# A change to a kernel

A Trainium2 kernel in raw Bass for eight cores. Each change is traced through the code before it is run; then its result is given, and at the end why.

## The inputs

The reference program's inputs, by name, type and shape, before any split over the cores:

~~~text
x: float32 [8, 64, 256]
ctx_768: float32 [8, 1601, 192]
L0_xattn_Wq: float32 [256, 1024]
L0_xattn_Wk: float32 [192, 1024]
L0_xattn_Wv: float32 [192, 1024]
L0_xattn_Wo: float32 [1024, 256]
L0_xattn_bo: float32 [256]
L0_attn_norm_w: float32 [256]
L0_attn_x_proj_w: float32 [144, 256]
L0_attn_dt_proj_w: float32 [256, 16]
L0_attn_dt_proj_b: float32 [256]
L0_attn_A_log: float32 [256, 64]
L0_attn_D: float32 [256]
L0_attn_out_proj_w: float32 [256, 256]
L0_ffn_weight: float32 [256, 256]
L0_ffn_bias: float32 [256]
~~~

## The kernel

This version passes the check below. Parts that the changes do not touch are left out, as marked.

~~~python
from contextlib import ExitStack
import numpy as np
import concourse.bass as bass
import concourse.mybir as mybir
F32 = mybir.dt.float32
F32R = mybir.dt.float32r
I32 = mybir.dt.int32
ALU = mybir.AluOpType
ACT = mybir.ActivationFunctionType
AX = mybir.AxisListType
P = 128
NCORES = 8
NQ, DM = 64, 256
NK, DC = 1601, 192
HEADS, DH = 16, 64
INNER = HEADS * DH
PAIRS = INNER // P
DT = DC - P
STATE, RANK = 64, 16
LN_EPS, RMS_EPS = 1e-5, 1e-6
FP6_MAX, FP6_BLOCK, SCALE_FLOOR = 7.5, 32, 1e-30
ROUND = 1.5 * 2.0 ** 23
KT = -(-NK // P)
KLAST = NK - (KT - 1) * P
NKP = NK + NK % 2
NG = 4
GROUPS = [(-(-KT * g // NG), -(-KT * (g + 1) // NG) - -(-KT * g // NG)) for g in range(NG)]
CHUNKS = [(k * P, min(n * P, NK - k * P)) for k, n in GROUPS]
RH, RW = DC + 2, 2 * DC + 2
PARTS = [(0, 32), (32, 32)]
NP = len(PARTS)
LAST = NP - 1
TILES = HEADS * NQ // P
TILE_PART = [p for p, (_, n) in enumerate(PARTS) for _ in range(HEADS * n // P)]
FIRST_TILE = [HEADS * q0 // P for q0, _ in PARTS]
LAST_TILE = [HEADS * (q0 + n) // P - 1 for q0, n in PARTS]
HEADS_IN = [P // n for _, n in PARTS]
RUNS = []
for part, (_, tokens_in) in enumerate(PARTS):
# ... lines 40 to 43 left out
NS = [512 // n for _, n in PARTS]
SG = [STATE // s for s in NS]
NCH = [2 * s for s in SG]
CH0 = [sum(NCH[:p]) for p in range(NP)]
BC_LOADS = 2
NLAST = PARTS[LAST][1]
K3 = 3 * NLAST
QGROUPS = HEADS // 4
EARLY_Q = -(-HEADS_IN[0] // 4)
Q_BATCHES = [(0, EARLY_Q), (EARLY_Q, EARLY_Q + 1), (EARLY_Q + 1, QGROUPS)]
WARM_UP = 11
PT_BUFS = 4
def tile_groups_needed(t):
    p = TILE_PART[t]
    return -(-HEADS_IN[p] * (t - FIRST_TILE[p] + 1) // 4)
STAGES = {"project": [24], "rc_rep": [24], "b_low": [24], "rs": [25], "dt_bias": [26],
          "dt": [27], "dtx": [27], "dta": [28, 28, 28, 28, 29, 30, 30, 31], "b_diag": [28, 28, 28, 28],
          "dtx_cols": [28], "dtx_low": [28], "decay": [29, 29, 30, 30, 31], "u": [29], "scan": [29]}
POOL_BY_TURNS = [f"{name} {i}" for i in range(4) for name in ("dta", "b_diag")]
TIMETABLE = [(step, k, i, name) for k, (name, at) in enumerate(STAGES.items()) for i, step in enumerate(at)]
TIMETABLE = sorted((step, POOL_BY_TURNS.index(f"{name} {i}") if f"{name} {i}" in POOL_BY_TURNS else -1 if k < 7 else 99, k, i, name)
                   for step, k, i, name in TIMETABLE)
WDT_STEP, XB_STEP = 13, 9
LATE_QK = {4 + k: EARLY_Q + 1 + k for k in range(QGROUPS - EARLY_Q - 1)}
WO_STEPS, OP_STEP = (6, 9), 14
FWQ_STEPS = [step for step in range(7, 4 * TILES) if step % 4 != 2]
def at_step(step):
    return [(0, name, i) for when, _, _, i, name in TIMETABLE if when == step]
def misc_turns():
    turns = []
    for step in range(4 * TILES):
        t, c = step // 4, step % 4
        if t >= 2 and c == 2:
            turns.append(("o", t - 2))
        if t >= 2 and c == 3:
            turns += [("ao", t - 2), ("out", t - 2)]
        for name, when in (("wdt", WDT_STEP), ("xb", XB_STEP), ("project", STAGES["project"][0])):
            if step == when:
                turns.append((name, 0))
    return turns + [("o", TILES - 2), ("ao", TILES - 2), ("out", TILES - 2), ("out", TILES - 1)]
MISC_TURNS = misc_turns()
def dta_on_act(p, i):
    return p == LAST and i in (6, 7)
def dta_on_pool(p, i):
    return not dta_on_act(p, i)
def gate_on_dve(p, i):
    return p == LAST and i >= 4
def chunks_done(where, p, i, yes):
    n = sum(where(pp, ii) == yes for pp in range(p) for ii in range(NCH[pp]))
    return n + sum(where(p, ii) == yes for ii in range(i + 1))
def key_rows(kt):
    return P if kt < KT - 1 else KLAST
def build_program():
    nc = bass.Bass("TRN2", target_bir_lowering=False)
    def din(name, shape):
        return nc.dram_tensor(name, shape, F32, kind="ExternalInput").ap()
    x_d = din("x", [NQ, DM])
    ctx_d, ctxT_d = din("ctx", [NK, DC]), din("ctxT", [P + 2 * DT, NK])
    wq_d, wk_d = din("wq", [QGROUPS, P, 2, 256]), din("wk", [QGROUPS, P, 2, 256])
    wv_d, wo_d = din("wv", [DC, INNER]), din("wo", [P, PAIRS, DM])
# ... lines 104 to 107 left out
    out_d = nc.dram_tensor("out", [NQ, DM], F32, kind="ExternalOutput").ap()
    bc_scratch = nc.dram_tensor("bc_scratch", [P * NQ], F32, kind="Internal").ap()
    es = ExitStack()
    def sb(name, shape, dt=F32):
        return es.enter_context(nc.sbuf_tensor(name, shape, dt))
    def sem(name):
        return es.enter_context(nc.semaphore(name))
    ident, one_c, eps_c = sb("ident", [P, P]), sb("one_c", [P, 1]), sb("eps_c", [P, 1])
    mean_mat, fold = sb("mean_mat", [P, P]), sb("fold", [P, P])
    same_token = sb("same_token", [K3, NLAST])
    exp_bits = sb("exp_bits", [P, 1], I32)
    wv_a, wv_b = sb("wv_a", [P, INNER]), sb("wv_b", [DT, INNER])
    wo, wo_sum, wo_mean = sb("wo_s", [P, PAIRS, DM]), sb("wo_sum", [P, PAIRS]), sb("wo_mean", [P, PAIRS])
    opT, opc, op_mean = sb("opT_s", [P, 2, DM]), sb("op_centered", [P, 2, DM]), sb("op_mean", [P, 2])
    xpT, WdtT, wdT = (sb(n, s) for n, s in (("xpT_s", [P, 2, 2 * STATE]), ("WdtT", [P, 2, DM]), ("wdT", [P, 2, DM])))
    negA, cols = sb("negA", [P, 2, STATE]), sb("cols_s", [P, 6])
    norm_c, dtb_c, D_c = cols[:, 0:2], cols[:, 2:4], cols[:, 4:6]
    bias_r, bo_r = sb("bias_r", [NQ, DM]), sb("bo_r", [NQ, DM])
    fw = sb("fw", [P, 2 * DM])
    fw_scale, fw_inv = sb("fw_scale", [P, 2 * DM // FP6_BLOCK]), sb("fw_inv", [P, 2 * DM // FP6_BLOCK])
    x0, xT0 = sb("x0", [NQ, DM]), sb("xT0", [P, 2, NQ])
    xb, xbT = sb("xb", [NQ, DM]), sb("xbT", [P, 2, NQ])
    xbc = x0
    qpH, qpL = sb("qpH", [P, 2, HEADS * NQ], F32R), sb("qpL", [P, 2, HEADS * NQ], F32R)
    ct = sb("ct", [P, 3 * NKP], F32R)
    ctH, ctL, ctT = (ct[:, NKP * k:NKP * (k + 1)] for k in range(3))
    rows = sb("rows", [P, KT, RW], F32R)
    cmax, nmax = sb("cmax", [P, 2, NG]), sb("nmax", [P, 2])
    prob = sb("prob", [P, NK])
    ptH = [sb(f"ptH{i}", [P, 4, P], F32R) for i in range(PT_BUFS)]
    ptL = [sb(f"ptL{i}", [P, 4, P], F32R) for i in range(PT_BUFS)]
    oraw = sb("oraw", [P, RW])
    rinv, olow, osb = sb("rinv", [P, 1]), sb("olow", [P, DC]), sb("osb", [P, DC])
    oT = sb("oT", [P, 2, P])
    ao = sb("ao", [P, PAIRS, NQ])
    NMAX = max(n for _, n in PARTS)
    rc, yT = sb("rc", [P, 2, NQ]), sb("yT", [P, 2, NQ])
    sq, ve = sb("sq", [P, 2, NMAX]), sb("ve", [P, 2, NMAX])
    rlog, rguess, rnew = (sb(n, [P, 2, NMAX]) for n in ("rlog", "rguess", "rnew"))
    per_part = [(f"_part{p}", n) for p, (_, n) in enumerate(PARTS)]
    rs = [sb("rs" + i, [P, 2, n]) for i, n in per_part]
    bc = [sb("bc" + i, [P, n]) for i, n in per_part]
    zdt0 = sb("zdt_part0", [P, 2, PARTS[0][1]])
    sp = [sb("sp" + i, [P, 2, n]) for i, n in per_part]
    dt_ = [sb("dt" + i, [P, 2, n]) for i, n in per_part]
    xw0 = sb("xw_part0", [P, 2, PARTS[0][1]])
    wsq0 = sb("wsq_part0", [P, PARTS[0][1]])
    xD = [sb("xD" + i, [P, 2, n]) for i, n in per_part]
    rms0 = sb("rms_part0", [P, PARTS[0][1]])
    decay_buf = [sb(f"decay{p}", [P, 2 * STATE * n]) for p, (_, n) in enumerate(PARTS)]
    state_buf = [sb(f"state{p}", [P, 2 * STATE * n]) for p, (_, n) in enumerate(PARTS)]
    bcr_buf = sb("bcr", [P, 2 * STATE * NMAX])
    def scan_view(bufs, p):
        return bufs[p][:].rearrange("p (h s q) -> p h s q", h=2, s=STATE)
# ... lines 162 to 176 left out
    HW = DM // 2
# ... lines 178 to 187 left out
    wk = decay_buf[1][:, 0:2048].rearrange("p (j m c) -> p j m c", j=QGROUPS, m=2)
    ctA, ctB = state_buf[0][:, 0:NK], state_buf[1][:, 0:NK]
    raw = bcr_buf[:, 0:KT * DC].rearrange("p (k d) -> p k d", k=KT)
    qd = bcr_buf[:, KT * DC:KT * DC + INNER].rearrange("p (m c) -> p m c", m=PAIRS)
    xp_dt, dtwT = (bcr_buf[0:RANK, KT * DC + INNER + DM * k:KT * DC + INNER + DM * k + DM] for k in range(2))
    fw_tmp = [decay_buf[1][:, 2048 + 2 * DM * i:2048 + 2 * DM * (i + 1)] for i in range(4)]
    bank = [es.enter_context(nc.psum_tensor(f"bank{i}", [P, 512], F32)) for i in range(8)]
    o_bank, misc = bank[6], bank[7]
    Q_BANK, QP_BANK = [bank[4], bank[5], bank[4]], [bank[6 + j % 2] for j in range(QGROUPS)]
    bc_ps = [(bank[6] if p == LAST else misc)[:, 0:n] for p, (_, n) in enumerate(PARTS)]
    z_ps = [(bank[2] if p == LAST else misc)[:, n:3 * n].rearrange("p (h q) -> p h q", h=2) for p, (_, n) in enumerate(PARTS)]
    ms_ps = [misc[:, 3 * n:4 * n] for _, n in PARTS]
    bT_ps = [bank[5][0:K3, 0:STATE] if p == LAST else misc[0:K3, P:P + STATE] for p in range(NP)]
    dtxT_ps = [(bank[2] if p == LAST else misc)[0:K3, 2 * P:4 * P] for p in range(NP)]
    def ps_pair(b, k):
        return b[:, P + 2 * NLAST * k:P + 2 * NLAST * (k + 1)].rearrange("p (h q) -> p h q", h=2)
    rguess1, zabs1 = (ps_pair(misc, k) for k in range(2))
    xw1, xD1 = (ps_pair(bank[0], k) for k in range(2))
    red_ps = [[bank[2 * h][:, 0:256] if p == LAST else bank[1][:, 256 * h:256 * h + 256] for h in range(2)] for p in range(NP)]
    fw_ps, c_ps, out_ps, var_ps, fT_ps = bank[4], bank[4], bank[5], bank[6], bank[1]
    mean_ps = bank[3][0:NQ, 0:1]
    U_BANKS = 5
    u_ps = [[misc, bank[0]] + [bank[3] if i % 2 or i == 2 else bank[6] for i in range(2, NCH[0])],
            [(misc, bank[6], bank[3], bank[4], bank[5])[i % U_BANKS] for i in range(NCH[LAST])]]
    s_x, s_xb, s_vec = sem("x_loaded"), sem("residual_loaded"), sem("vectors_loaded")
    s_wq = [sem(f"wq_loaded{j}") for j in range(QGROUPS)]
    s_wk = [sem(f"wk_loaded{j}") for j in range(QGROUPS)]
    s_ct = [sem(f"ctx_columns_loaded{c}") for c in range(NG)]
    s_raw = [sem(f"ctx_rows_loaded{g}") for g in range(NG)]
    s_wv, s_wo, s_small, s_fw = (sem(n) for n in ("wv_loaded", "wo_loaded", "small_weights_loaded", "ffn_weight_loaded"))
    s_id0, s_ident, s_const, s_cleared = sem("ident_cleared"), sem("ident_ready"), sem("constants_ready"), sem("constants_cleared")
    s_ve, s_guess, s_x0 = sem("x_variance"), sem("x_rsqrt_guess"), sem("x_normalized")
    s_x0T, s_xT0 = sem("x_transposed"), sem("x_columns_ready")
    s_q, s_qdA, s_qdD = sem("q_summed"), sem("q_low_placed"), sem("q_high_placed")
    s_qp, s_qpH, s_qpL = sem("qprime_summed"), sem("qprime_high"), sem("qprime_low")
    s_ctH, s_ctL, s_ctTh, s_ctT = sem("ctx_high"), sem("ctx_low"), sem("ctx_tail_high"), sem("ctx_tail")
    s_rowH, s_rowL = sem("rows_high"), sem("rows_low")
    s_wdt_mm = sem("dt_weight_summed")
    s_expA, s_negA = sem("exp_a_log"), sem("neg_a")
    s_fwq, s_fwT, s_wdT = sem("ffn_weight_steps"), sem("ffn_weight_transposed"), sem("ffn_weight_ready")
    s_wmean, s_woc, s_opc = sem("weight_means"), sem("wo_centered_ready"), sem("out_proj_centered_ready")
    s_xbc, s_xbt = sem("residual_centered"), sem("residual_transposed")
    s_scores, s_nmax, s_exp = sem("scores_summed"), sem("negmax"), sem("exp_done")
    s_pt, s_ptH, s_ptL = sem("prob_transposed"), sem("prob_high"), sem("prob_low")
    s_pv, s_oraw, s_norm, s_o = sem("pv_summed"), sem("pv_copied"), sem("normalize_steps"), sem("o_normalized")
    s_oT, s_ao = sem("o_transposed"), sem("ao_summed")
    s_misc, s_last_oT, s_last_ao = sem("misc_bank_read"), sem("last_oT_copied"), sem("last_ao_copied")
    s_op, s_sq, s_bcp, s_ms, s_zp, s_var, s_var1, s_rsq = (sem(n) for n in (
        "out_projected", "squared", "bc_projected", "mean_square", "dt_projected", "variances", "rms_variance", "rsqrt_guess"))
    s_bc, s_bcst, s_sp = (sem(n) for n in (
        "bc_ready", "bc_stored", "softplus_log"))
    s_z, s_xD, s_dt, s_dtx = ([sem(f"{n}_part{p}") for p in range(NP)] for n in ("dt_folded", "skip_ready", "dt_ready", "dt_x_ready"))
    s_cr = [[sem(f"c_loaded{p}_{k}") for k in range(BC_LOADS)] for p in range(NP)]
    s_decay0 = sem("first_decays_cleared")
    s_dtaP, s_dA, s_dAx = sem("dta_ready_pool"), sem("decay_ready"), sem("state_decay_ready")
    s_rc3 = sem("residual_repeated")
    s_bT, s_bH, s_bL = sem("b_transposed"), sem("b_high"), sem("b_low")
    s_bd, s_xwA = sem("b_spread"), sem("scaled_residual_ready")
    s_dxT, s_dxH, s_dxL = sem("dtx_transposed"), sem("dtx_high"), sem("dtx_low")
    s_seed0, s_seed1, s_seed, s_u = sem("seed_exponent"), sem("seed_decay"), sem("seed_ready"), sem("u_summed")
    s_scan = [sem(f"scan_done_part{p}") for p in range(NP)]
    s_gP, s_gD = sem("gated_pool"), sem("gated_dve")
# ... lines 250 to 255 left out
    def wait(eng, s, value):
        if value > 0:
            eng.wait_ge(s, value)
    def linker(eng, s):
        count = [0]
        def mark(ins):
            count[0] += 1
            ins.then_inc(s, 1)
        def sync():
            eng.wait_ge(s, count[0])
        def sync_but(n):
            eng.wait_ge(s, count[0] - n)
        def link(ins):
            mark(ins)
            sync()
        return mark, sync, link, sync_but
    def chunk(p, i):
        h, g = i // SG[p], i % SG[p]
        return h, g, slice(g * NS[p], (g + 1) * NS[p])
    def tokens(p):
        return slice(PARTS[p][0], PARTS[p][0] + PARTS[p][1])
    def dta_done(p, i):
        return s_dtaP, chunks_done(dta_on_pool, p, i, True)
    def gate_done(p, i):
        on = gate_on_dve(p, i)
        return (s_gD if on else s_gP), chunks_done(gate_on_dve, p, i, on)
    def pt_of(t, g):
        return bank[4 + g % 2] if t < TILES - 1 or g < 2 else bank[g - 2]
    def oT_of(t):
        return misc if t < TILES - 1 else bank[4]
    def o_of(t):
        return o_bank if t < TILES - 1 else bank[2]
    def ao_of(t):
        return misc if t < TILES - 1 else bank[5]
    act_states = [NS[LAST] * i + k for i in range(NCH[LAST]) if dta_on_act(LAST, i) for k in range(NS[LAST])]
    ACT_STATES = [act_states[3 * i:3 * i + 3] if i < 5 else act_states[15:] for i in range(6)]
    def decay_done(p, i):
        if dta_on_act(p, i):
            return s_dAx, act_states.index(NS[p] * i + NS[p] - 1) + 1
        return s_dA, sum(not dta_on_act(pp, ii) for pp in range(p + 1) for ii in range(NCH[pp] if pp < p else i + 1))
    def misc_turn(name, k):
        return MISC_TURNS.index((name, k))
    def qprime_columns(q, j, run):
        p0, count, n = run
        c0 = HEADS * PARTS[p0][0]
        return q[:, :, c0:c0 + HEADS * n * count].rearrange("p k (r c) -> p k r c", r=count)[:, :, :, 4 * n * j:4 * n * (j + 1)]
    def qprime_bank(j, run):
        p0, count, n = run
        c0 = 4 * PARTS[p0][0]
        return QP_BANK[j][:].rearrange("p (k c) -> p k c", k=2)[:, :, c0:c0 + 4 * n * count].rearrange(
            "p k (r c) -> p k r c", r=count)
    def dta(eng, p, i):
        h, g, s = chunk(p, i)
        n = PARTS[p][1] - 1
        return eng.tensor_tensor(dA[p][:, h, s, 1:], dt_[p][:, h, 1:].unsqueeze(1).broadcast_to([P, NS[p], n]),
                                 negA[:, h, s].unsqueeze(2).broadcast_to([P, NS[p], n]), ALU.mult)
    def b_spread(eng, p, g):
        s = slice(g * NS[p], (g + 1) * NS[p])
        return eng.tensor_tensor(b_diag[p][g], b_split[p][:, s].bitcast(F32).unsqueeze(2).broadcast_to([K3, NS[p], NLAST]),
                                 same_token[:].unsqueeze(1).broadcast_to([K3, NS[p], NLAST]), ALU.mult)
    def by_block(v):
        return v.rearrange("p (k e) -> p k e", e=FP6_BLOCK)
    def spread(v, p):
        return v.unsqueeze(1).broadcast_to([P, 2, PARTS[p][1]])
    QUANT_OPS = 13
    def quantize_op(eng, k, src, v, b, c2, d, scale, inv, out, factor=None):
# ... lines 322 to 324 left out
        if k == 0:
            return eng.tensor_reduce(scale, by_block(src), AX.X, ALU.max, apply_absolute_value=True)
        if k == 1:
            return eng.tensor_scalar(scale, scale, 1.0 / FP6_MAX / 8, SCALE_FLOOR / 8, ALU.mult, ALU.max)
        if k == 2:
            return eng.reciprocal(inv, scale)
        if k == 3:
            return eng.tensor_tensor(by_block(v), by_block(src), inv.unsqueeze(2).broadcast_to(blocks), ALU.mult)
        if k == 4:
            return eng.tensor_tensor(b.bitcast(I32), v.bitcast(I32), exp_bits[:].broadcast_to([P, n * FP6_BLOCK]),
                                     ALU.bitwise_and)
        if k == 5:
            return eng.tensor_scalar(c1, b, ROUND / 8, ROUND, ALU.mult, ALU.max)
        if k == 6:
            return eng.tensor_scalar(c2, b, (ROUND + 1) / 8, ROUND + 1, ALU.mult, ALU.max)
        if k == 7:
            return eng.tensor_tensor(d, v, c1, ALU.add)
        if k == 8:
            return eng.tensor_tensor(b, v, c2, ALU.add)
        if k == 9:
            return eng.tensor_tensor(d, d, c1, ALU.subtract)
        if k == 10:
            return eng.tensor_tensor(b, b, c2, ALU.subtract)
        if k == 11:
            return eng.tensor_tensor(d, d, b, ALU.min)
        if factor is None:
            return eng.tensor_tensor(by_block(out), by_block(d), scale.unsqueeze(2).broadcast_to(blocks), ALU.mult)
        return eng.scalar_tensor_tensor(by_block(out), by_block(d), factor, scale.unsqueeze(2).broadcast_to(blocks),
                                        ALU.mult, ALU.mult)
    with es, nc.Block() as block:
        @block.sync
        def _(sp_):
            sp_.dma_start(x0[:], x_d).then_inc(s_x, 16)
            def load_q(j):
                sp_.dma_start(wq[:, j], wq_d[j]).then_inc(s_wq[j], 16)
                sp_.dma_start(wk[:, j], wk_d[j]).then_inc(s_wk[j], 16)
            def load_columns(c):
                c0, n = CHUNKS[c]
                sp_.dma_start(ctA[:, c0:c0 + n], ctxT_d[0:P, c0:c0 + n]).then_inc(s_ct[c], 16)
                sp_.dma_start(ctB[:, c0:c0 + n], ctxT_d[P:P + 2 * DT, c0:c0 + n]).then_inc(s_ct[c], 16)
            def load_rows(g):
                k0, n = GROUPS[g]
                full = n if k0 + n < KT else n - 1
                src = ctx_d[k0 * P:(k0 + full) * P, :].rearrange("(k p) d -> p k d", k=full)
                sp_.dma_start(raw[:, k0:k0 + full, :], src).then_inc(s_raw[g], 16)
                if full < n:
                    sp_.dma_start(raw[0:KLAST, KT - 1, :], ctx_d[(KT - 1) * P:NK, :]).then_inc(s_raw[g], 16)
            for j in range(EARLY_Q):
                load_q(j)
            for c in range(NG):
                load_columns(c)
            for j in range(EARLY_Q, QGROUPS):
                load_q(j)
            for g in range(NG):
                load_rows(g)
            sp_.dma_start(wo[:], wo_d).then_inc(s_wo, 16)
            sp_.dma_start(wv_a[:], wv_d[0:P, :]).then_inc(s_wv, 16)
            sp_.dma_start(wv_b[:], wv_d[P:DC, :]).then_inc(s_wv, 16)
            for dst, src in ((negA[:], negA_d), (xp_dt, xp_dt_d), (dtwT, dtwT_d), (xpT[:], xpT_d), (opT[:], opT_d)):
                sp_.dma_start(dst, src).then_inc(s_small, 16)
            sp_.dma_start(xb[:], x_d).then_inc(s_xb, 16)
            for dst, src in ((cols[:], cols_d), (bias_r[:], fb_d.partition_broadcast(NQ)),
                             (bo_r[:], bo_d.partition_broadcast(NQ))):
                sp_.dma_start(dst, src).then_inc(s_vec, 16)
            sp_.dma_start(fw[:], fw_d.rearrange("p h d -> p (h d)")).then_inc(s_fw, 16)
            for p, (q0, n) in enumerate(PARTS):
                sp_.wait_ge(s_bc, p + 1)
                mine = bc_scratch[P * q0:P * (q0 + n)]
                sp_.dma_start(mine.rearrange("(s q) -> s q", q=n)[STATE:P], bc[p][STATE:P, :]).then_inc(s_bcst, 16)
                sp_.wait_ge(s_rowL, NG)
                sp_.wait_ge(s_qp, QGROUPS)
                sp_.wait_ge(s_wdt_mm, 1)
                if p == LAST:
                    sp_.wait_ge(s_scores, NG * TILES)
                sp_.wait_ge(s_bcst, 16 * (p + 1))
                for k in range(BC_LOADS):
                    states = slice(STATE // BC_LOADS * k, STATE // BC_LOADS * (k + 1))
                    src = mine.rearrange("(w s q) -> w s q", w=2, q=n)[1, states]
                    sp_.dma_start(bcr[p][:, 1, states], src.partition_broadcast(P)).then_inc(s_cr[p][k], 16)
            sp_.wait_ge(s_sum, 1)
            sp_.dma_start(out_d, out_sb[:]).then_inc(s_out, 16)
            sp_.wait_ge(s_out, 16)
        @block.gpsimd
        def _(pool):
            mark, sync, link, _ = linker(pool, s_pch)
            pool.memset(ident[:], 0.0).then_inc(s_id0, 1)
            pool.wait_ge(s_id0, 1)
            pool.affine_select(out=ident[:], in_=ident[:], compare_op=ALU.not_equal, fill=1.0, base=0,
                               pattern=[[-1, P]], channel_multiplier=1).then_inc(s_ident, 1)
            pool.memset(one_c[:], 1.0)
            pool.memset(eps_c[:], LN_EPS)
            pool.memset(mean_mat[:], 1.0 / DM)
            pool.memset(exp_bits[:], 0x7F800000)
            pool.memset(rows[:, :, DC:DC + 1].bitcast(F32), 1.0)
            pool.memset(rows[:, :, DC + 1:RH].bitcast(F32), 0.0)
            for t in (ctH, ctL, ctT):
                pool.memset(t[:, NK:NKP].bitcast(F32), 0.0)
            pool.memset(prob[:, 0:DM], 0.0)
            pool.memset(qd, 0.0).then_inc(s_cleared, 1)
            for c, (c0, n) in enumerate(CHUNKS):
                pool.wait_ge(s_ctTh, c + 1)
                low = ctT[DT:P, c0:c0 + n]
                pool.tensor_tensor(low, ctB[DT:P, c0:c0 + n], low.bitcast(F32), ALU.subtract).then_inc(s_ctT, 1)
            pool.wait_ge(s_ctT, NG)
            for g, (k0, n) in enumerate(GROUPS):
                pool.wait_ge(s_rowH, g + 1)
                full = n if k0 + n < KT else n - 1
                last = pool.tensor_tensor(rows[:, k0:k0 + full, RH:RW], raw[:, k0:k0 + full, :],
                                          rows[:, k0:k0 + full, 0:DC].bitcast(F32), ALU.subtract)
                if full < n:
                    link(last)
                    last = pool.tensor_tensor(rows[0:KLAST, KT - 1, RH:RW], raw[0:KLAST, KT - 1, :],
                                              rows[0:KLAST, KT - 1, 0:DC].bitcast(F32), ALU.subtract)
                last.then_inc(s_rowL, 1)
            pool.wait_ge(s_rowL, NG)
            pool.wait_ge(s_ident, 1)
            for k in range(2):
                link(pool.tensor_tensor(fold[:, NQ * k:NQ * k + NQ], ident[:, 0:NQ], ident[:, NQ:P], ALU.add))
            pool.tensor_tensor(fold[:], fold[:], mean_mat[:], ALU.mult).then_inc(s_const, 1)
            link(pool.tensor_tensor(same_token[:], ident[0:K3, 0:NLAST], ident[0:K3, NLAST:2 * NLAST], ALU.add))
            pool.tensor_tensor(same_token[:], same_token[:], ident[0:K3, 2 * NLAST:K3], ALU.add).then_inc(s_const, 1)
            half = PAIRS // len(WO_STEPS)
            for k in range(len(WO_STEPS)):
                pool.wait_ge(s_wmean, k + 1)
# ... lines 449 to 453 left out
            def tail(p, name, i):
                n = PARTS[p][1]
                rs0, rs1 = rs[p][:, 0, :], rs[p][:, 1, :]
                if name == "project":
                    pool.wait_ge(s_qpL, QGROUPS * len(RUNS))
                    pool.wait_ge(s_ctL, NG)
                    pool.memset(dA[0][:, :, :, 0], 0.0).then_inc(s_decay0, 1)
                    pool.wait_ge(s_sq, 1)
# ... lines 462 to 535 left out
        def _(act):
# ... lines 537 to 541 left out
            act.wait_ge(s_x0T, 1)
            act.activation(xT0[:].rearrange("p h q -> p (h q)"), bank[5][:, 0:2 * NQ], ACT.Copy).then_inc(s_xT0, 1)
            def place_q(batch):
                b, (j0, j1) = Q_BANK[batch], Q_BATCHES[batch]
                act.wait_ge(s_q, j1)
                act.wait_ge(s_cleared, 1)
                act.activation(qd[0:DH, 2 * j0:2 * j1, 0:NQ],
                               b[0:DH, 0:P * (j1 - j0)].rearrange("p (m q) -> p m q", q=NQ),
                               ACT.Copy, scale=DH ** -0.5).then_inc(s_qdA, j1 - j0)
            def qprime_high(j):
                act.wait_ge(s_qp, j + 1)
                for run in RUNS:
                    act.activation(qprime_columns(qpH, j, run), qprime_bank(j, run), ACT.Copy).then_inc(s_qpH, 1)
            def columns_tail(c):
                c0, n = CHUNKS[c]
                act.wait_ge(s_ct[c], 32)
                act.activation(ctT[:, c0:c0 + n], ctB[:, c0:c0 + n], ACT.Copy).then_inc(s_ctTh, 1)
            def rows_high(g):
                k0, n = GROUPS[g]
                full = n if k0 + n < KT else n - 1
                act.wait_ge(s_raw[g], 16 * (1 + (full < n)))
                last = act.activation(rows[:, k0:k0 + full, 0:DC], raw[:, k0:k0 + full, :], ACT.Copy)
                if full < n:
                    last = act.activation(rows[0:KLAST, KT - 1, 0:DC], raw[0:KLAST, KT - 1, :], ACT.Copy)
                last.then_inc(s_rowH, 1)
            def exp_of_chunk(t, c):
                c0, n = CHUNKS[c]
                act.wait_ge(s_nmax, t + 1)
                wait(act, s_pt, NG * (t - 1) + c + 1)
                act.activation(prob[:, c0:c0 + n], bank[c][:, 0:n], ACT.Exp,
                               bias=nmax[:, t % 2:t % 2 + 1]).then_inc(s_exp, 1)
            def high_of_group(t, g):
                k0, n = GROUPS[g]
                i = NG * t + g
                act.wait_ge(s_pt, i + 1)
                wait(act, s_pv, i + 1 - PT_BUFS)
                act.activation(ptH[i % PT_BUFS][:, 0:n, :], pt_of(t, g)[:, 0:n * P].rearrange("p (n q) -> p n q", n=n),
                               ACT.Copy).then_inc(s_ptH, 1)
            def copy_o(t):
                act.wait_ge(s_pv, NG * (t + 1))
                wait(act, s_o, t)
                act.activation(oraw[:], o_bank[:, 0:RW], ACT.Copy).then_inc(s_oraw, 1)
            def copy_oT(t):
                act.wait_ge(s_oT, t + 1)
                act.activation(oT[:, 0, :], oT_of(t)[:, 0:P], ACT.Copy)
                act.activation(oT[0:DT, 1, :], oT_of(t)[0:DT, P:2 * P], ACT.Copy).then_inc(
                    s_misc if t < TILES - 1 else s_last_oT, 1)
            def copy_ao(t):
                p = TILE_PART[t]
                m0 = (t - FIRST_TILE[p]) * HEADS_IN[p] // 2
                act.wait_ge(s_ao, t + 1)
                act.activation(ao[:, m0:m0 + HEADS_IN[p] // 2, tokens(p)],
                               ao_of(t)[:, 0:DH].rearrange("p (m q) -> p m q", q=PARTS[p][1]), ACT.Copy).then_inc(
                                   s_misc if t < TILES - 1 else s_last_ao, 1)
            def act_decays(batch):
                act.wait_ge(s_dt[LAST], 1)
                act.wait_ge(s_negA, 1)
                for k in ACT_STATES[batch]:
                    h, g, s = chunk(LAST, k // NS[LAST])
                    s0 = s.start + k % NS[LAST]
                    act.activation(dA[LAST][:, h, s0, 1:], dt_[LAST][:, h, 1:], ACT.Exp,
                                   scale=negA[:, h, s0:s0 + 1]).then_inc(s_dAx, 1)
            def tail(p, name, i):
                n = PARTS[p][1]
                x = rc[:, :, tokens(p)]
                if name == "rc_rep":
                    if p < LAST:
                        act.wait_ge(s_sq, 1)
                        act.wait_ge(s_ctT, NG)
                    act.activation(rc3[p], x.unsqueeze(2).broadcast_to([P, 2, 3, n]), ACT.Copy).then_inc(s_rc3, 1)
                if name == "square":
# ... lines 613 to 756 left out
        def _(dve):
# ... lines 758 to 762 left out
            dve.wait_ge(s_guess, 1)
            def newton(tmp, out, guess, v):
                link(dve.scalar_tensor_tensor(tmp, guess, -0.5, v, ALU.mult, ALU.mult))
                link(dve.tensor_tensor(tmp, tmp, guess, ALU.mult))
                link(dve.scalar_tensor_tensor(out, tmp, 1.5, guess, ALU.add, ALU.mult))
            newton(x0rs[:], x0rs[:], x0guess[:], ve0[:])
            dve.tensor_scalar(x0[:], x0[:], mv[:, 0:1], x0rs[:], ALU.subtract, ALU.mult).then_inc(s_x0, 1)
            def place_q(batch):
                b, (j0, j1) = Q_BANK[batch], Q_BATCHES[batch]
                dve.wait_ge(s_q, j1)
                dve.wait_ge(s_cleared, 1)
                dve.tensor_scalar(qd[DH:P, 2 * j0:2 * j1, NQ:P],
                                  b[DH:P, 0:P * (j1 - j0)].rearrange("p (m q) -> p m q", q=NQ),
                                  DH ** -0.5, None, ALU.mult).then_inc(s_qdD, j1 - j0)
            def qprime_low(j):
                dve.wait_ge(s_qpH, (j + 1) * len(RUNS))
                for run in RUNS:
                    dve.tensor_tensor(qprime_columns(qpL, j, run), qprime_bank(j, run),
                                      qprime_columns(qpH, j, run).bitcast(F32), ALU.subtract).then_inc(s_qpL, 1)
            def columns(c):
                c0, n = CHUNKS[c]
                dve.wait_ge(s_ct[c], 32)
                dve.tensor_copy(ctH[:, c0:c0 + n], ctA[:, c0:c0 + n]).then_inc(s_ctH, 1)
                dve.wait_ge(s_ctH, c + 1)
                dve.tensor_tensor(ctL[:, c0:c0 + n], ctA[:, c0:c0 + n], ctH[:, c0:c0 + n].bitcast(F32),
                                  ALU.subtract).then_inc(s_ctL, 1)
            def chunk_max(t, c):
                _, n = CHUNKS[c]
                dve.wait_ge(s_scores, NG * t + c + 1)
                ins = dve.tensor_reduce(cmax[:, t % 2, c:c + 1], bank[c][:, 0:n], AX.X, ALU.max)
                if c == NG - 1:
                    link(ins)
                    wait(dve, s_exp, NG * (t - 1))
                    dve.tensor_reduce(nmax[:, t % 2:t % 2 + 1], cmax[:, t % 2, :], AX.X, ALU.max,
                                      negate=True).then_inc(s_nmax, 1)
            def low_of_group(t, g):
                k0, n = GROUPS[g]
                i = NG * t + g
                dve.wait_ge(s_ptH, i + 1)
                dve.tensor_tensor(ptL[i % PT_BUFS][:, 0:n, :], pt_of(t, g)[:, 0:n * P].rearrange("p (n q) -> p n q", n=n),
                                  ptH[i % PT_BUFS][:, 0:n, :].bitcast(F32), ALU.subtract).then_inc(s_ptL, 1)
            def normalize_o(t, k):
                o = oraw if t < TILES - 3 else o_of(t)
                if k == 0:
                    if t < TILES - 3:
                        dve.wait_ge(s_oraw, t + 1)
                    else:
                        dve.wait_ge(s_pv, NG * (t + 1))
                    dve.reciprocal(rinv[:], o[:, DC:DC + 1]).then_inc(s_norm, 1)
                if k == 1:
                    dve.wait_ge(s_norm, 2 * t + 1)
                    dve.tensor_scalar(olow[:], o[:, RH:RW], rinv[:], None, ALU.mult).then_inc(s_norm, 1)
                if k == 2:
                    dve.wait_ge(s_norm, 2 * t + 2)
                    wait(dve, s_oT, t)
                    dve.scalar_tensor_tensor(osb[:], o[:, 0:DC], rinv[:], olow[:], ALU.mult, ALU.add).then_inc(s_o, 1)
            def add_out(t):
                p = TILE_PART[t]
                n, x = PARTS[p][1], rc[:, :, tokens(p)]
                if t == 0:
                    dve.wait_ge(s_misc, misc_turn("xb", 0) + 1)
                dve.wait_ge(s_op, t + 1)
                before = xbT[:, :, tokens(p)] if t == FIRST_TILE[p] else x
                dve.tensor_tensor(x, misc[:, 0:2 * n].rearrange("p (h q) -> p h q", h=2), before, ALU.add).then_inc(s_misc, 1)
                if t == LAST_TILE[0]:
                    dve.wait_ge(s_misc, misc_turn("out", t) + 1)
                    dve.tensor_tensor(sq[:, :, 0:n], x, x, ALU.mult).then_inc(s_sq, 1)
            def fw_step(k):
                if k == 0:
                    dve.wait_ge(s_fw, 16)
                    dve.wait_ge(s_qp, QGROUPS)
                    dve.wait_ge(s_cleared, 1)
                else:
                    dve.wait_ge(s_fwq, k)
                quantize_op(dve, k, fw[:], *fw_tmp, fw_scale[:], fw_inv[:], fw[:]).then_inc(s_fwq, 1)
            def tail(p, name, i):
# ... lines 839 to 899 left out
                if name == "gate":
                    dve.wait_ge(s_scan[p], i + 1)
                    dve.wait_ge(s_cr[p][g * BC_LOADS // SG[p]], 16)
                    dve.tensor_tensor(dA[p][:, h, s], hs[p][:, h, s], bcr[p][:, 1, s, :], ALU.mult).then_inc(s_gD, 1)
                if name == "bank":
                    dve.wait_ge(s_red, 2 * p + (i + 1 if p == LAST else 2))
                    dve.tensor_reduce(yT[:, i, tok], red_ps[p][i].rearrange("p (k q) -> p q k", q=n), AX.X, ALU.add).then_inc(s_y, 1)
# ... lines 907 to 910 left out
                    def q(k, half):
                        c, b = slice(HW // 2 * half, HW // 2 * (half + 1)), slice(2 * half, 2 * half + 2)
                        return quantize_op(dve, k, c_ps[:, c], fq[0][:, c], fq[1][:, c], fq[2][:, c], fq[3][:, c],
                                           fscale[:, b], finv[:, b], fq[4][:, c], fnew[:])
                    def both(k):
                        for half in range(2):
                            sync_but(1)
                            mark(q(k, half))
# ... lines 919 to 947 left out
                    sync_but(1)
                    mark(dve.tensor_tensor(fnew[:], fnew[:], fguess[:], ALU.mult))
                    mark(q(11, 1))
                    sync_but(1)
                    link(dve.scalar_tensor_tensor(fnew[:], fnew[:], 1.5, fguess[:], ALU.add, ALU.mult))
                    for half in range(2):
                        q(12, half).then_inc(s_fq, 1)
                if name == "ffn_out":
                    dve.wait_ge(s_fo, 1)
                    dve.scalar_tensor_tensor(out_sb[:], out_ps[0:NQ, 0:DM], out_mean[:], bias_r[:], ALU.add, ALU.add).then_inc(s_sum, 1)
            place_q(0)
            for c in range(NG // 2):
                columns(c)
            for j in range(EARLY_Q):
                qprime_low(j)
            place_q(1)
            for c in range(NG // 2, NG):
                columns(c)
            for t in range(TILES):
                for c in range(NG):
                    step = 4 * t + c
                    if t == TILES - 1 and c == 1:
                        for k in range(3):
                            normalize_o(t - 2, k)
                    if 2 <= t < TILES - 1 and c == 1:
                        normalize_o(t - 2, 0)
                    chunk_max(t, c)
                    if 2 <= t < TILES - 1 and c == 1:
                        normalize_o(t - 2, 1)
                    if t >= 1:
                        low_of_group(t - 1, c)
                    if 2 <= t < TILES - 1 and c == 1:
                        normalize_o(t - 2, 2)
                    if t >= 2 and c == 3:
                        add_out(t - 2)
                    if t == 0 and c == NG - 1:
                        qprime_low(EARLY_Q)
                        place_q(2)
                    if step in LATE_QK:
                        qprime_low(LATE_QK[step])
                    if step == XB_STEP - 2:
                        dve.wait_ge(s_xb, 16)
                        dve.wait_ge(s_vec, 16 * 3)
                        link(dve.tensor_tensor(xb[:], xb[:], bo_r[:], ALU.add))
                        link(dve.bn_stats(xst[:], xb[:]))
                        link(dve.bn_aggr(xmv[:], xst[:]))
                        dve.wait_ge(s_xT0, 1)
                        dve.tensor_scalar(xbc[:], xb[:], xmv[:, 0:1], None, ALU.subtract).then_inc(s_xbc, 1)
                    if step == WDT_STEP:
                        dve.wait_ge(s_expA, 1)
                        dve.tensor_scalar(negA[:], negA[:], -1.0, None, ALU.mult).then_inc(s_negA, 1)
                    if step in FWQ_STEPS[:QUANT_OPS]:
                        fw_step(FWQ_STEPS.index(step))
# ... lines 1001 to 1027 left out
            for i in range(2):
                tail(0, "bank", i)
            for i in range(2):
                tail(LAST, "bank", i)
            tail(LAST, "ffn_quant", 0)
            tail(LAST, "mean", 0)
            tail(LAST, "ffn_out", 0)
        @block.tensor
        def _(pe):
            def keep_warm(count, moving):
                for _ in range(count):
                    pe.matmul(misc[:, 0:DM], ident[:], moving, start=True, stop=True)
            pe.wait_ge(s_ident, 1)
            for _ in range(WARM_UP):
                pe.matmul(misc[:, 0:P], ident[:], ident[:], start=True, stop=True)
            pe.wait_ge(s_x0, 1)
            for k in range(2):
                last = pe.transpose(bank[5][:, NQ * k:NQ * k + NQ], x0[:, P * k:P * k + P], ident[0:NQ, 0:NQ])
            last.then_inc(s_x0T, 1)
            pe.wait_ge(s_xT0, 1)
            def project_q(batch):
                b, (j0, j1) = Q_BANK[batch], Q_BATCHES[batch]
                for j in range(j0, j1):
                    pe.wait_ge(s_wq[j], 16)
                    for m in range(2):
                        c = P * (j - j0) + NQ * m
                        o = b[:, c:c + NQ]
                        pe.matmul(o, wq[:, j, 0, P * m:P * m + P], xT0[:, 0, :], start=True, stop=False)
                        last = pe.matmul(o, wq[:, j, 1, P * m:P * m + P], xT0[:, 1, :], start=False, stop=True)
                last.then_inc(s_q, j1 - j0)
            def project_qk(j):
# ... lines 1059 to 1063 left out
                for k in range(2):
                    for m in range(2):
                        for p0, count, n in RUNS:
                            c0 = 256 * k + 4 * PARTS[p0][0]
                            o = QP_BANK[j][:, c0:c0 + 4 * n * count].rearrange("p (r m a q) -> p m a r q", r=count, m=2, a=2)[:, m]
                            q = qd[:, 2 * j + m, :].rearrange("p (a q) -> p a q", a=2)[:, :, PARTS[p0][0]:PARTS[p0][0] + n * count]
                            last = pe.matmul(o, wk[:, j, m, P * k:P * k + P], q.rearrange("p a (r q) -> p a r q", r=count),
                                             start=True, stop=True)
                last.then_inc(s_qp, 1)
            def scores(t, c):
                p = TILE_PART[t]
                c0, n = CHUNKS[c]
                n += n % 2
                groups = tile_groups_needed(t) * len(RUNS)
                if c == 0:
                    pe.wait_ge(s_qpH, groups)
                if t == 0:
                    pe.wait_ge(s_ctH, c + 1)
                wait(pe, s_exp, NG * (t - 1) + c + 1)
                o = bank[c][:, 0:n]
                keys = slice(c0, c0 + n)
                H, L = ([q[:, k, P * t:P * t + P] for k in range(2)] for q in (qpH, qpL))
                pe.matmul(o, H[0], ctH[:, keys], start=True, stop=False)
                if t == 0:
                    pe.wait_ge(s_ctL, c + 1)
                pe.matmul(o, H[0], ctL[:, keys], start=False, stop=False)
                if c == 0:
                    pe.wait_ge(s_qpL, groups)
                pe.matmul(o, L[0], ctH[:, keys], start=False, stop=False)
                if t == 0:
                    pe.wait_ge(s_ctT, c + 1)
                pe.matmul(o, H[1], ctT[:, keys], start=False, stop=False)
                pe.matmul(o, L[1], ctT[:, keys], start=False, stop=True).then_inc(s_scores, 1)
            def transpose_group(t, g):
                k0, n = GROUPS[g]
                pe.wait_ge(s_exp, NG * t + g + 1)
                if t < TILES - 1 or g < 2:
                    wait(pe, s_ptL, NG * t + g - 1)
                if t == TILES - 1 and g == 2:
                    pe.wait_ge(s_scan[0], 2)
                for k in range(n):
                    m = key_rows(k0 + k)
                    last = pe.transpose(pt_of(t, g)[0:m, k * P:k * P + P], prob[:, (k0 + k) * P:(k0 + k) * P + m], ident[:])
                last.then_inc(s_pt, 1)
            def pv_group(t, g):
                k0, n = GROUPS[g]
                i = NG * t + g
                pe.wait_ge(s_ptL, i + 1)
                if t == 0:
                    pe.wait_ge(s_rowL, g + 1)
                if t == 0 and g == 0:
                    pe.wait_ge(s_qpL, (QGROUPS - 1) * len(RUNS))
                if g == 0 and t < TILES - 2:
                    wait(pe, s_oraw, t)
                if g == 0 and t == TILES - 2:
                    pe.wait_ge(s_o, t)
                if g == 0 and t == TILES - 1:
                    pe.wait_ge(s_exp, NG * t + 3)
                for k in range(n):
                    m = key_rows(k0 + k)
                    pe.matmul(o_of(t)[:, 0:RW], ptH[i % PT_BUFS][0:m, k, :], rows[0:m, k0 + k, :],
                              start=k0 + k == 0, stop=False)
                    last = pe.matmul(o_of(t)[:, 0:RH], ptL[i % PT_BUFS][0:m, k, :], rows[0:m, k0 + k, 0:RH],
                                     start=False, stop=k0 + k == KT - 1)
                last.then_inc(s_pv, 1)
            def transpose_o(t):
                pe.wait_ge(s_o, t + 1)
                if t < TILES - 1:
                    wait(pe, s_misc, misc_turn("o", t))
                if t == TILES - 3:
                    pe.wait_ge(s_scan[0], 1)
                pe.transpose(oT_of(t)[:, 0:P], osb[:, 0:P], ident[:])
                pe.transpose(oT_of(t)[0:DT, P:2 * P], osb[:, P:DC], ident[:]).then_inc(s_oT, 1)
            def project_v(t):
                p = TILE_PART[t]
# ... lines 1139 to 1146 left out
                def head(k):
                    c = ((t - FIRST_TILE[p]) * HEADS_IN[p] + k) * DH
                    o = ao_of(t)[DH * (k % 2):DH * (k % 2) + DH, n * (k // 2):n * (k // 2) + n]
                    return slice(c, c + DH), o, slice(n * k, n * k + n)
                for k in heads:
                    c, o, q = head(k)
                    pe.matmul(o, wv_a[:, c], oT[:, 0, q], start=k < 2, stop=False)
                for k in heads:
                    c, o, q = head(k)
                    last = pe.matmul(o, wv_b[:, c], oT[0:DT, 1, q], start=False, stop=k >= HEADS_IN[p] - 2)
                last.then_inc(s_ao, 1)
            def project_out(t):
# ... lines 1159 to 1170 left out
            def tail(p, name, i):
# ... lines 1172 to 1204 left out
                if name == "rows":
                    pe.wait_ge(s_scan[LAST], 4)
                    for h in range(2):
                        pe.matmul(c_ps[NQ * h:NQ * h + NQ, 0:HW], rc[:, h, :], ident[:], start=True, stop=False)
                if name == "mean":
                    pe.wait_ge(s_y, 2 * NP)
# ... lines 1211 to 1220 left out
                if name == "u":
# ... lines 1222 to 1235 left out
                    else:
# ... lines 1237 to 1240 left out
                        wait(pe, s_scan[p], i + 1 - U_BANKS)
                    u = pe.matmul(u_ps[p][i][:], dtx_cols[p][:, P * h:P * h + P], b_diag[p][g], start=True, stop=p < LAST)
                    if p == LAST:
                        pe.wait_ge(s_seed, h + 1)
                        u = pe.matmul(u_ps[p][i][:].rearrange("p (s q) -> p s q", q=n)[:, :, 0], ident[:], seed[:, h, s],
                                      start=False, stop=True)
                    u.then_inc(s_u, 1)
                if name == "reduce_high":
                    h, g, s = chunk(p, i)
                    pe.matmul(red_ps[p][h], ident[:], dA[p][:, h, s.start + 256 // n:s.stop], start=False, stop=False)
                if name in ("reduce", "reduce_low"):
                    h, g, s = chunk(p, i)
# ... lines 1253 to 1265 left out
                    if i == half[0]:
                        pe.wait_ge(s_xD[p], 1)
                        pe.matmul(red_ps[p][h][:, 0:n], ident[:], xD[p][:, h, :], start=False, stop=False)
                if name == "y_proj":
                    pe.wait_ge(s_opc, 1)
                    pe.wait_ge(s_y, 2 * NP)
                    for h in range(2):
                        for f in range(2):
                            last = pe.matmul(c_ps[NQ * f:NQ * f + NQ, 0:HW], yT[:, h, :], opc[:, h, HW * f:HW * f + HW],
                                             start=False, stop=h == 1)
                    last.then_inc(s_yp, 1)
                    for h in range(2):
                        pe.matmul(out_ps[0:NQ, HW * h:HW * h + HW], rc[:, h, :], ident[:], start=h == 0, stop=False)
                    for h in range(2):
                        pe.matmul(out_ps[0:NQ, 0:DM], yT[:, h, :], opT[:, h, :], start=False, stop=False)
                    keep_warm(2, wdT[:, 0, :])
                if name == "ffn_quant":
                    pe.wait_ge(s_const, 2)
                    pe.wait_ge(s_fss, 1)
                    pe.matmul(var_ps[:, 0:1], fold[:], fsum[:], start=True, stop=True).then_inc(s_fvar, 1)
                if name == "ffn_transpose":
                    pe.wait_ge(s_fq, 2)
                    pe.transpose(fT_ps[:, 0:P], fq[4], ident[:]).then_inc(s_fT, 1)
                if name == "ffn_out":
                    pe.wait_ge(s_fqT, 1)
                    for h in range(2):
                        last = pe.matmul(out_ps[0:NQ, 0:DM], fqT[:, h, :], wdT[:, h, :], start=False, stop=h == 1)
                    last.then_inc(s_fo, 1)
            project_q(0)
# ... lines 1295 to 1298 left out
            for t in range(TILES):
                for c in range(NG):
# ... lines 1301 to 1327 left out
                    if step == WDT_STEP:
# ... lines 1329 to 1331 left out
                        for k in range(2):
                            last = pe.matmul(misc[:, DM * k:DM * k + DM], xp_dt[:, P * k:P * k + P], dtwT,
                                             start=True, stop=True)
                        last.then_inc(s_wdt_mm, 1)
                    if step == XB_STEP:
# ... lines 1337 to 1398 left out
    def halves(w):
        w = np.asarray(w)
        return w.reshape(2, P, -1).transpose(1, 0, 2)
# ... lines 1402 to 1427 left out
~~~

## The check

Each version is built for the chip and then run in the instruction-level simulator with its race detector on. The run must end, and the outputs must be finite and agree with the reference within bounds. A version can fail by a data race, a semaphore race, a deadlock, NaN or inf, wrong values, a read of memory that it has not written, or a refusal by the build. The simulator fills memory that was never written with NaN and refuses most reads of bytes that still belong to an earlier tile.

## Change 1, to the kernel above

~~~diff
--- before.py
+++ after.py
@@ -131,6 +131,8 @@
     qpH, qpL = sb("qpH", [P, 2, HEADS * NQ], F32R), sb("qpL", [P, 2, HEADS * NQ], F32R)
     ct = sb("ct", [P, 3 * NKP], F32R)
     ctH, ctL, ctT = (ct[:, NKP * k:NKP * (k + 1)] for k in range(3))
+    ODD_CHUNKS = [CHUNKS[c] for c in (1, 3)]
+    tail2 = sb("ct_tail_odd", [P, sum(n + n % 2 for _, n in ODD_CHUNKS)], F32R)
     rows = sb("rows", [P, KT, RW], F32R)
     cmax, nmax = sb("cmax", [P, 2, NG]), sb("nmax", [P, 2])
     prob = sb("prob", [P, NK])
@@ -220,7 +222,7 @@
     s_x0T, s_xT0 = sem("x_transposed"), sem("x_columns_ready")
     s_q, s_qdA, s_qdD = sem("q_summed"), sem("q_low_placed"), sem("q_high_placed")
     s_qp, s_qpH, s_qpL = sem("qprime_summed"), sem("qprime_high"), sem("qprime_low")
-    s_ctH, s_ctL, s_ctTh, s_ctT = sem("ctx_high"), sem("ctx_low"), sem("ctx_tail_high"), sem("ctx_tail")
+    s_ctH, s_ctL, s_ctTh, s_ctT, s_tail2 = sem("ctx_high"), sem("ctx_low"), sem("ctx_tail_high"), sem("ctx_tail"), sem("ctx_tail_odd")
     s_rowH, s_rowL = sem("rows_high"), sem("rows_low")
     s_wdt_mm = sem("dt_weight_summed")
     s_expA, s_negA = sem("exp_a_log"), sem("neg_a")
@@ -351,6 +353,9 @@
             return eng.tensor_tensor(by_block(out), by_block(d), scale.unsqueeze(2).broadcast_to(blocks), ALU.mult)
         return eng.scalar_tensor_tensor(by_block(out), by_block(d), factor, scale.unsqueeze(2).broadcast_to(blocks),
                                         ALU.mult, ALU.mult)
+    def odd_tail(c):
+        first = 0 if c == 1 else ODD_CHUNKS[0][1] + ODD_CHUNKS[0][1] % 2
+        return tail2[DT:P, first:first + CHUNKS[c][1] + CHUNKS[c][1] % 2]
     with es, nc.Block() as block:
         @block.sync
         def _(sp_):
@@ -419,6 +424,7 @@
             pool.memset(rows[:, :, DC + 1:RH].bitcast(F32), 0.0)
             for t in (ctH, ctL, ctT):
                 pool.memset(t[:, NK:NKP].bitcast(F32), 0.0)
+            pool.memset(tail2[:, CHUNKS[1][1] + CHUNKS[3][1]:].bitcast(F32), 0.0)
             pool.memset(prob[:, 0:DM], 0.0)
             pool.memset(qd, 0.0).then_inc(s_cleared, 1)
             for c, (c0, n) in enumerate(CHUNKS):
@@ -786,6 +792,8 @@
                 dve.wait_ge(s_ctH, c + 1)
                 dve.tensor_tensor(ctL[:, c0:c0 + n], ctA[:, c0:c0 + n], ctH[:, c0:c0 + n].bitcast(F32),
                                   ALU.subtract).then_inc(s_ctL, 1)
+                if c % 2:
+                    dve.tensor_copy(odd_tail(c)[:, 0:n], ctB[DT:P, c0:c0 + n]).then_inc(s_tail2, 1)
             def chunk_max(t, c):
                 _, n = CHUNKS[c]
                 dve.wait_ge(s_scores, NG * t + c + 1)
@@ -971,7 +979,9 @@
                             normalize_o(t - 2, k)
                     if 2 <= t < TILES - 1 and c == 1:
                         normalize_o(t - 2, 0)
-                    chunk_max(t, c)
+                    if c % 2:
+                        chunk_max(t, c - 1)
+                        chunk_max(t, c)
                     if 2 <= t < TILES - 1 and c == 1:
                         normalize_o(t - 2, 1)
                     if t >= 1:
@@ -1093,7 +1103,13 @@
                 if t == 0:
                     pe.wait_ge(s_ctT, c + 1)
                 pe.matmul(o, H[1], ctT[:, keys], start=False, stop=False)
-                pe.matmul(o, L[1], ctT[:, keys], start=False, stop=True).then_inc(s_scores, 1)
+                if c % 2:
+                    if t == 0:
+                        pe.wait_ge(s_tail2, c // 2 + 1)
+                    e0, en = CHUNKS[c - 1]
+                    pe.matmul(bank[c - 1][:, 0:en], L[1][0:DT], ctT[0:DT, e0:e0 + en],
+                              start=False, stop=True).then_inc(s_scores, 1)
+                    pe.matmul(o, L[1][DT:P], odd_tail(c), start=False, stop=True).then_inc(s_scores, 1)
             def transpose_group(t, g):
                 k0, n = GROUPS[g]
                 pe.wait_ge(s_exp, NG * t + g + 1)
~~~

### Trace

1. Hunks in order.
 - `tail2` is a new F32R SBUF buffer. `ODD_CHUNKS` picks chunks 1 and 3.
 - Semaphore `s_tail2` is added.
 - `odd_tail(c)` returns partitions 64 to 127 of `tail2` for an odd chunk.
 - Pool clears the pad column of `tail2`, ahead of the `qd` memset.
 - DVE `columns(c)` for odd c copies `ctB[DT:P]` into `tail2` and increments `s_tail2`.
 - The DVE main loop runs `chunk_max(t, c - 1)` and `chunk_max(t, c)` together at odd c.
 - PE `scores` drops the K=128 `L[1]` matmul. At odd c it issues two K=64 matmuls, into `bank[c - 1]` and `bank[c]`, each incrementing `s_scores`.

2. Shapes. KT = 13 and KLAST = 65. GROUPS = (0,4), (4,3), (7,3), (10,3). CHUNKS = (0,512), (512,384), (896,384), (1280,321). `tail2` has 384 + 322 = 706 columns. The memset starts at 384 + 321 = 705, so it covers column 705 only. `odd_tail(1)` is columns 0:384. `odd_tail(3)` is 384:706, and its copy writes 384:705. Every column that PE reads on partitions 64 to 127 has one writer. Partitions 0 to 63 of columns 0 to 704 are never written, and `odd_tail` never names them.

3. Space. `tail2` adds 706 × 4 = 2824 B per partition. Bytes of the printed buffers: constants 1676, `wv` 8192, `wo` and its sums 8256, `opT`/`opc`/`op_mean` 4104, `xpT`/`WdtT`/`wdT` 5120, `negA` and `cols` 536, biases 2048, `fw` and scales 2176, x buffers 3072, `qpH`/`qpL` 16384, `ct` 19224, `rows` 20072, maxima 40, `prob` 6404, `ptH`/`ptL` 16384, o buffers 3084, `oT` and `ao` 3072, `rc`/`yT` 1024, norm scratch 1280, per-part buffers 3072, scan buffers 81920. The sum is 207140 B, and 209964 B with `tail2`. The Trainium skill's SBUF page gives about 208 KiB usable, so about 2,900 B remain. Lines 162 to 176 and 178 to 187 may hold more allocations or only views, so the full total cannot be formed. A space risk stays open.

4. Is the arithmetic still right? `ctB` is one 128-row block. ACT copies it to `ctT`, and Pool turns rows 64:128 into `ctB` minus high. So rows 0:64 are the high tail and rows 64:128 the low tail, which needs both halves of `ctB` and of `qpH[:, 1]` to hold the same 64 channels. The matmul `H[1]` × `ctT` still gives qH·(kH + kL). The old `L[1]` × `ctT` gave qL·(kH + kL). The new even product is `L[1][0:DT]` × `ctT[0:DT]` = qL·kH. The odd product is `L[1][DT:P]` × a rounded copy of `ctB[DT:P]`, also qL·kH. Only qL·kL goes, a product of two rounding residues, which the first 128 channels already omit. The host lines for `ctxT` and `wk` are left out, but the duplication follows from how `H[1]` is used.

5. Are the matmul operands legal? Even: both operands start at partition 0 with K=64. Odd: both start at 64 with K=64. Output is M=128 with N = 512, 384, 384 and 322, each within a bank and even. `tail2` is F32R and written by an F32R-output copy like `ctH`. For c=3, `o` has 322 columns because `n += n % 2` ran, and `odd_tail(3)` has 322.

6. Can the two row tiles collide in PSUM? The Trainium skill's PSUM page warns that two writes from different row tiles of one tiling mode into one bank × quadrant raise an error. Here rows 0:64 write `bank[c - 1]` and rows 64:128 write `bank[c]`. The previous write to `bank[c]` uses the whole array, so it shares rows with both. The next `scores` call starts with a K=128 matmul on another bank. The two tiles never aim at one bank.

7. Does leaving the even group open lose its sum? `scores(t, 0)` starts `bank[0]` and ends after four matmuls. `scores(t, 1)` issues start=True on `bank[1]`, which clears bits in that bank only, then adds to `bank[0]`. Anything writing `bank[0]` or `bank[2]` in between would break it. Transposes use banks 4 and 5 until tile 7, g=2, where `bank[0]` is used after `s_exp` reaches 31, so after all scores of tile 7. `u_ps[0][1]` is `bank[0]`, but the timetable has only u 0 at step 29, in `misc`. Reuse before scores(7,1) would also precede the exp of `bank[0]`, which needs `s_nmax` 8. The PE lines placing later u matmuls are left out.

8. `s_scores` counts. For t=0: c=0 adds none, c=1 gives 1 then 2, c=2 none, c=3 gives 3 then 4. For t=3: 13, 14, 15, 16. For t=7 it ends at 32, which sync's `wait_ge(s_scores, NG * TILES)` needs. `chunk_max(t, c)` waits for 4t+c+1, so chunk 0 waits for 1, raised by its own closing matmul. The TensorE page says matmuls finish in program order, row tiles included. Value and bank match.

9. Deadlock? PE in `scores(t, 1)` must not need DVE work queued behind `chunk_max(t, 0)`. DVE formerly stopped at even c for `scores(t, c)`; now it goes straight to `low_of_group(t - 1, c)`. At odd c it stops for `scores(t, c)`, exactly where `chunk_max(t, c)` stopped before. So DVE reaches nothing later in terms of PE progress, except the even maximum. Its only product is `cmax`, used at c=3. At step 3, `qprime_low(1)` follows `chunk_max(0, 3)`, and scores(0,3) needs only group 0. At step 5, group 3 is unpacked, before tile 3. Tile 7 runs `normalize_o(5, k)` before the pair at c=1, as before. A left-out wait on an even `s_scores` count is the remaining unknown.

10. `s_tail2`. The DVE copy in columns(1) raises 1 and the one in columns(3) raises 2. PE waits `c // 2 + 1`: 1 at c=1, 2 at c=3. DVE increments only, PE waits only. The copies follow the `s_ctL` increments with no new wait.

11. Source of the copy. `columns(c)` waits `s_ct[c]` 32, so both DMAs of the chunk have landed in `ctA` and `ctB`; ACT and Pool only read `ctB`. `ctB` lies in `state_buf[1]`, overwritten later. Could a later writer overtake the new read? A printed user, `rc_rep`, waits `s_sq` and `s_ctT`. `s_sq` comes after DVE waited on `s_op`, and PE raised that after waiting for `s_tail2` 2. The new read is behind that chain.

12. The pad. Pool clears column 705 before `qd` with `s_cleared`; `place_q` waits for `s_cleared`, and q' reaches PE through `s_qdA`/`s_qdD` and `s_qpH`. PE also waits `s_ctT` 4, a later Pool instruction. The GpSimd queue is FIFO per core, and each instruction's increment needs all eight cores, so the pad is written first.

13. `cmax` columns 2 and 3 are now written back to back, then `link(ins)` waits on column 3's reduce. VectorE is a strict FIFO and, by the VectorE page, the next operation does not start until the pipe empties, so column 2 is complete when column 3's increment arrives.

14. Bank reuse across tiles: the late write to `bank[c - 1]` at tile t follows `scores(t, c - 1)`, which waited `s_exp` 4(t-1)+c, so the old contents are already read.

15. Forecast: a pass. The riskiest access is the deferred accumulation into `bank[c - 1]`; the `s_scores` increment on that very matmul, waited for by `chunk_max`, closes it. The left-out allocations set against about 2,900 B, and unseen waits on `s_scores`, keep some doubt.

Verdict before the run: it passes the check (chance of passing: 82 in 100).

### Result

The version passed the check. It also gave the right result on a Trainium2 chip.

## Why change 1 passed

A near version failed with a data race:

~~~text
RaceCondition: Serialization hazard (Pool instruction with Q7 core 4 writing SBUF partitions 64-79 then Pool instruction with Q7 core 0 writing SBUF partitions 64-79): the earlier instruction is Pool instruction #15 and engine Pool is only synchronized with Pool instructions through #5 when the current instruction issues; two Q7 cores both reading, or both writing, the same 16 SBUF partitions at the same time can corrupt data and hang the Pool engine (seen on trn2 hardware). Make the Pool engine wait for the earlier instruction's completion before it issues the current one.
Earlier instruction:
I-116 :  PL Memset out=[dt.float32@ct_set+4805:[[4806, 128], [1, 1]]] mode=Const constant=0 
[cut]
~~~

From that version to this one:

~~~diff
--- before.py
+++ after.py
@@ -425,5 +425,5 @@
             for t in (ctH, ctL, ctT):
                 pool.memset(t[:, NK:NKP].bitcast(F32), 0.0)
-            pool.memset(odd_tail(3)[:, NK - CHUNKS[3][0]:].bitcast(F32), 0.0)
+            pool.memset(tail2[:, CHUNKS[1][1] + CHUNKS[3][1]:].bitcast(F32), 0.0)
             pool.memset(prob[:, 0:DM], 0.0)
             pool.memset(qd, 0.0).then_inc(s_cleared, 1)
~~~

The place easiest to break is the added Pool memset of the pad, with no wait between it and its neighbours. The start partition decides which Q7 core serves which rows (settled fact). The passing line `pool.memset(tail2[:, CHUNKS[1][1] + CHUNKS[3][1]:].bitcast(F32), 0.0)` starts at partition 0, like the `ctT` pad memset before it and `prob` and `qd` after it. Each core therefore meets only its own rows, in its own order.

The near version's `odd_tail(3)[...]` starts at `DT` = 64. Core 0 then serves partitions 64-79, which core 4 serves in the earlier memset. The message names that earlier one: `ct_set+4805` is 2 × 1602 + 1601, the last column of `ctT`. Different bytes do not help; the message's rule concerns two cores both reading, or both writing, the same 16 partitions. The later instruction is cut from the message, but every other Pool instruction is also in the version that passed, so it is the `odd_tail(3)` memset, the only differing line.

The deferred product into `bank[c - 1]` holds as well: the group stays open, start=True on `bank[c]` clears that bank only, and the closing matmul itself raises the `s_scores` count that `chunk_max(t, c - 1)` awaits.

The trace in hindsight. The forecast was right. Steps 7 and 8 carried it for the PSUM change, but no step asked which Q7 core serves which rows. Step 12 showed only that the pad is written before its reader; step 2 gave the extent of the memset, not its start partition against its neighbours.

Step 13 is false: "the next operation does not start until the pipe empties, so column 2 is complete". The VectorE page calls that drain a start-to-start gap, not a visibility fence. What the code shows is `link(ins)` on the later reduce in a strict FIFO queue.

Step 3's sum recounts to 209964 B with about 2,900 B left. The build settles that doubt, and the run settles step 9's unseen `s_scores` waits. Steps 3, 4, 7, 9 and 11 leaned partly on left-out lines.

To carry over. When a Pool instruction is added beside others with no wait between them, compare the start partitions of their operands: a slice starting at 64 next to a full-height one puts two Q7 cores on the same 16 partitions even when the bytes differ.
